# Float picked ids placed over their int32 buffer, and the dense features fed to the first layer through a separate load and the z transpose step

A Trainium2 kernel in raw Bass, reviewed for correctness before it was run.

## The reference

~~~python
import numpy as np
import jax
import jax.numpy as jnp
def _softmax(x, axis=-1):
    return jax.nn.softmax(x, axis=axis)
def _gelu(x):
    return jax.nn.gelu(x, approximate=True)
def _silu(x):
    return jax.nn.silu(x)
def _sigmoid(x):
    return jax.nn.sigmoid(x)
def _layernorm(x, axis=-1, eps=1e-05):
    m = jnp.mean(x, axis=axis, keepdims=True)
    v = jnp.var(x, axis=axis, keepdims=True)
    return (x - m) / jnp.sqrt(v + eps)
def _scatter_add(tgt, idx, src, axis=0):
    return tgt.at[idx].add(src)
def _segment_sum(src, seg, n):
    return jax.ops.segment_sum(src, seg, n)
kernel_name = 'mk_dlrm_tower_d1_rec_r8_be10d7'
def setup_inputs(seed: int=0):
    np.random.seed(seed)
    _w = jnp.asarray
    def _rec_inputs():
        import jax
        import jax.numpy as jnp
        _tk = jax.random.key(seed)
        ids = jnp.stack([jax.random.randint(jax.random.fold_in(_tk, 200 + f), (2048,), 0, v, jnp.int32) for f, v in enumerate([125000, 1000, 12500, 12500, 12500, 12500, 12500, 12500, 12500, 1250, 12500, 12500, 1000, 1000, 1000, 1250, 1000, 1000, 1000, 1250, 1000, 1250, 1000, 1000, 1000, 1000])], axis=1)
        tbl_0 = 0.05 * jax.random.normal(jax.random.fold_in(_tk, 500 + 0), (125000, 128), jnp.float32)
        tbl_1 = 0.05 * jax.random.normal(jax.random.fold_in(_tk, 500 + 1), (1000, 128), jnp.float32)
        tbl_2 = 0.05 * jax.random.normal(jax.random.fold_in(_tk, 500 + 2), (12500, 128), jnp.float32)
        tbl_3 = 0.05 * jax.random.normal(jax.random.fold_in(_tk, 500 + 3), (12500, 128), jnp.float32)
        tbl_4 = 0.05 * jax.random.normal(jax.random.fold_in(_tk, 500 + 4), (12500, 128), jnp.float32)
        tbl_5 = 0.05 * jax.random.normal(jax.random.fold_in(_tk, 500 + 5), (12500, 128), jnp.float32)
        tbl_6 = 0.05 * jax.random.normal(jax.random.fold_in(_tk, 500 + 6), (12500, 128), jnp.float32)
        tbl_7 = 0.05 * jax.random.normal(jax.random.fold_in(_tk, 500 + 7), (12500, 128), jnp.float32)
        tbl_8 = 0.05 * jax.random.normal(jax.random.fold_in(_tk, 500 + 8), (12500, 128), jnp.float32)
        tbl_9 = 0.05 * jax.random.normal(jax.random.fold_in(_tk, 500 + 9), (1250, 128), jnp.float32)
        tbl_10 = 0.05 * jax.random.normal(jax.random.fold_in(_tk, 500 + 10), (12500, 128), jnp.float32)
        tbl_11 = 0.05 * jax.random.normal(jax.random.fold_in(_tk, 500 + 11), (12500, 128), jnp.float32)
        tbl_12 = 0.05 * jax.random.normal(jax.random.fold_in(_tk, 500 + 12), (1000, 128), jnp.float32)
        tbl_13 = 0.05 * jax.random.normal(jax.random.fold_in(_tk, 500 + 13), (1000, 128), jnp.float32)
        tbl_14 = 0.05 * jax.random.normal(jax.random.fold_in(_tk, 500 + 14), (1000, 128), jnp.float32)
        tbl_15 = 0.05 * jax.random.normal(jax.random.fold_in(_tk, 500 + 15), (1250, 128), jnp.float32)
        tbl_16 = 0.05 * jax.random.normal(jax.random.fold_in(_tk, 500 + 16), (1000, 128), jnp.float32)
        tbl_17 = 0.05 * jax.random.normal(jax.random.fold_in(_tk, 500 + 17), (1000, 128), jnp.float32)
        tbl_18 = 0.05 * jax.random.normal(jax.random.fold_in(_tk, 500 + 18), (1000, 128), jnp.float32)
        tbl_19 = 0.05 * jax.random.normal(jax.random.fold_in(_tk, 500 + 19), (1250, 128), jnp.float32)
        tbl_20 = 0.05 * jax.random.normal(jax.random.fold_in(_tk, 500 + 20), (1000, 128), jnp.float32)
        tbl_21 = 0.05 * jax.random.normal(jax.random.fold_in(_tk, 500 + 21), (1250, 128), jnp.float32)
        tbl_22 = 0.05 * jax.random.normal(jax.random.fold_in(_tk, 500 + 22), (1000, 128), jnp.float32)
        tbl_23 = 0.05 * jax.random.normal(jax.random.fold_in(_tk, 500 + 23), (1000, 128), jnp.float32)
        tbl_24 = 0.05 * jax.random.normal(jax.random.fold_in(_tk, 500 + 24), (1000, 128), jnp.float32)
        tbl_25 = 0.05 * jax.random.normal(jax.random.fold_in(_tk, 500 + 25), (1000, 128), jnp.float32)
        _rk = jax.random.fold_in(_tk, 7)
        r_dense_x = -0.000514642 + 1.00011 * jax.random.normal(jax.random.fold_in(_rk, 101), (2048, 128), jnp.float32)
        W_top1 = 0.0456912 * jax.random.normal(jax.random.fold_in(_tk, 801), (479, 512), jnp.float32)
        W_top2 = 0.0441942 * jax.random.normal(jax.random.fold_in(_tk, 802), (512, 256), jnp.float32)
        W_top3 = 0.0625 * jax.random.normal(jax.random.fold_in(_tk, 803), (256, 1), jnp.float32)
        b_top1 = jnp.zeros((512,), jnp.float32)
        b_top2 = jnp.zeros((256,), jnp.float32)
        return (r_dense_x, ids, tbl_0, tbl_1, tbl_2, tbl_3, tbl_4, tbl_5, tbl_6, tbl_7, tbl_8, tbl_9, tbl_10, tbl_11, tbl_12, tbl_13, tbl_14, tbl_15, tbl_16, tbl_17, tbl_18, tbl_19, tbl_20, tbl_21, tbl_22, tbl_23, tbl_24, tbl_25, W_top1, b_top1, W_top2, b_top2, W_top3)
    r_dense_x, ids, tbl_0, tbl_1, tbl_2, tbl_3, tbl_4, tbl_5, tbl_6, tbl_7, tbl_8, tbl_9, tbl_10, tbl_11, tbl_12, tbl_13, tbl_14, tbl_15, tbl_16, tbl_17, tbl_18, tbl_19, tbl_20, tbl_21, tbl_22, tbl_23, tbl_24, tbl_25, W_top1, b_top1, W_top2, b_top2, W_top3 = _rec_inputs()
    def _L0_rec_setup():
        import jax, jax.numpy as jnp
        import numpy as np
        F = 26
        D = 128
        B = 2048
        _TRIU_I, _TRIU_J = np.triu_indices(F + 1, k=1)
        _TRIU_I = jnp.asarray(_TRIU_I)
        _TRIU_J = jnp.asarray(_TRIU_J)
        key = jax.random.key(seed)
        k1, k2 = jax.random.split(key)
        sparse_x = jax.random.normal(k1, (B, F, D), dtype=jnp.float32)
        dense_x = jax.random.normal(k2, (B, D), dtype=jnp.float32)
        return {'sparse_x': sparse_x, 'dense_x': dense_x}
    _L0_rec_all = _L0_rec_setup()
    _L0_rec_in = {k: v for k, v in _L0_rec_all.items() if k in ()}
    del _L0_rec_all
    return {'r_dense_x': r_dense_x, 'ids': ids, 'tbl_0': tbl_0, 'tbl_1': tbl_1, 'tbl_2': tbl_2, 'tbl_3': tbl_3, 'tbl_4': tbl_4, 'tbl_5': tbl_5, 'tbl_6': tbl_6, 'tbl_7': tbl_7, 'tbl_8': tbl_8, 'tbl_9': tbl_9, 'tbl_10': tbl_10, 'tbl_11': tbl_11, 'tbl_12': tbl_12, 'tbl_13': tbl_13, 'tbl_14': tbl_14, 'tbl_15': tbl_15, 'tbl_16': tbl_16, 'tbl_17': tbl_17, 'tbl_18': tbl_18, 'tbl_19': tbl_19, 'tbl_20': tbl_20, 'tbl_21': tbl_21, 'tbl_22': tbl_22, 'tbl_23': tbl_23, 'tbl_24': tbl_24, 'tbl_25': tbl_25, 'W_top1': W_top1, 'b_top1': b_top1, 'W_top2': W_top2, 'b_top2': b_top2, 'W_top3': W_top3}
def reference(r_dense_x, ids, tbl_0, tbl_1, tbl_2, tbl_3, tbl_4, tbl_5, tbl_6, tbl_7, tbl_8, tbl_9, tbl_10, tbl_11, tbl_12, tbl_13, tbl_14, tbl_15, tbl_16, tbl_17, tbl_18, tbl_19, tbl_20, tbl_21, tbl_22, tbl_23, tbl_24, tbl_25, W_top1, b_top1, W_top2, b_top2, W_top3):
    import jax
    import jax.numpy as jnp
    def _L0_rec_ref(sparse_x, dense_x):
        import jax, jax.numpy as jnp
        import numpy as np
        F = 26
        D = 128
        B = 2048
        _TRIU_I, _TRIU_J = np.triu_indices(F + 1, k=1)
        _TRIU_I = jnp.asarray(_TRIU_I)
        _TRIU_J = jnp.asarray(_TRIU_J)
        combined = jnp.concatenate([sparse_x, dense_x[:, None, :]], axis=1)
        interact = jnp.einsum('bfd,bgd->bfg', combined, combined)
        return interact[:, _TRIU_I, _TRIU_J]
    e = jnp.stack([tbl_0[ids[:, 0]], tbl_1[ids[:, 1]], tbl_2[ids[:, 2]], tbl_3[ids[:, 3]], tbl_4[ids[:, 4]], tbl_5[ids[:, 5]], tbl_6[ids[:, 6]], tbl_7[ids[:, 7]], tbl_8[ids[:, 8]], tbl_9[ids[:, 9]], tbl_10[ids[:, 10]], tbl_11[ids[:, 11]], tbl_12[ids[:, 12]], tbl_13[ids[:, 13]], tbl_14[ids[:, 14]], tbl_15[ids[:, 15]], tbl_16[ids[:, 16]], tbl_17[ids[:, 17]], tbl_18[ids[:, 18]], tbl_19[ids[:, 19]], tbl_20[ids[:, 20]], tbl_21[ids[:, 21]], tbl_22[ids[:, 22]], tbl_23[ids[:, 23]], tbl_24[ids[:, 24]], tbl_25[ids[:, 25]]], axis=1)
    z = _L0_rec_ref(e, r_dense_x)
    z = z.reshape(z.shape[0], -1)
    h = jnp.concatenate([z, r_dense_x], axis=1)
    h = jnp.maximum(h @ W_top1 + b_top1, 0.0)
    h = jnp.maximum(h @ W_top2 + b_top2, 0.0)
    y = h @ W_top3
    return y
_drawn_inputs = setup_inputs
def setup_inputs(seed=0):
    import zlib
    import numpy as np
    out = dict(_drawn_inputs(seed))
    spreads = {'b_top1': (0.0, 0.1), 'b_top2': (0.0, 0.1)}
    factors = {}
    for name, (base, spread) in spreads.items():
        noise = np.random.default_rng([zlib.crc32(name.encode()), seed]).standard_normal(out[name].shape)
        drawn = base * np.exp(spread * noise) if base else spread * noise
        out[name] = jnp.asarray(drawn.astype(out[name].dtype))
    for name, factor in factors.items():
        out[name] = (out[name] * factor).astype(out[name].dtype)
    return out
~~~

## The kernel before

This version passed the check below.

~~~python
from contextlib import ExitStack
import concourse.bass as bass
from concourse import mybir
ALU = mybir.AluOpType
ACT = mybir.ActivationFunctionType
F32 = mybir.dt.float32
F32R = mybir.dt.float32r
I32 = mybir.dt.int32
P = 128
SPARSE = 26
FEATS = SPARSE + 1
FPAD = 32
GCOLS = FEATS - 1
D = 128
TILE = 128
TPI = 2
NB = TILE * TPI
QUADS = TILE // 4
STEPS = 4
QPS = QUADS // STEPS
GSN = TPI * STEPS
PICKED = [1, 12, 13, 14, 16, 17, 18, 20]
GATHERED = [f for f in range(SPARSE) if f not in PICKED]
NP_, NGA = len(PICKED), len(GATHERED)
SLOTS = GATHERED + [SPARSE] + PICKED
ROWS, CHUNKS = 125, 8
OH_BUFS = 2
T_GROUPS = [range(g, min(g + 4, NGA + 1)) for g in range(0, NGA + 1, 4)]
NPP, NT = NP_ // 2, len(T_GROUPS)
NGROUPS = NPP + TPI * NT
ORDER = [
    ("pick", 0), ("turn", 0, 0), ("turn", 0, 1), ("pairs", 0), ("pick", 1), ("turn", 0, 2),
    ("pairs", 1), ("turn", 0, 3), ("turn", 0, 4), ("layer", 0), ("pick", 2), ("layer", 1), ("pick", 3),
    ("layer", 2), ("turn", 1, 0), ("turn", 1, 1), ("layer", 3), ("turn", 1, 2), ("turn", 1, 3), ("turn", 1, 4),
    *(("gram", 0, m) for m in range(STEPS)), *(("gram", 1, m) for m in range(STEPS)),
]
BANKED = [e for e in ORDER if e[0] in ("pick", "turn")]
assert NP_ % 2 == 0 and NGROUPS % 2 == 0 and len(BANKED) == NGROUPS
def steps(first):
    return [e for e in ORDER if not (first and e[0] in ("pairs", "layer"))]
def group(*what):
    return BANKED.index(what)
def turned(t):
    return group("turn", t, NT - 1) + 1
def pair_blocks():
    return [
        (1, 0, 0, 16, 16, 11),
        (1, 0, 0, 8, 8, 8),
        (1, 0, 16, 8, 24, 3),
        (3, 8, 0, 4, 4, 4),
        (6, 4, 0, 2, 2, 2),
        (1, 0, 24, 2, 26, 1),
        (13, 2, 0, 1, 1, 1),
    ]
def pair_order():
    def row(f, g):
        f, g = sorted((SLOTS[f], SLOTS[g]))
        return f * (FEATS - 1) - f * (f - 1) // 2 + g - f - 1
    return [row(f0 + n * step + r, g0 + n * step + c)
            for blocks, step, f0, rows, g0, cols in pair_blocks()
            for n in range(blocks) for r in range(rows) for c in range(cols)]
NPAIRS = FEATS * (FEATS - 1) // 2
KC = 4
ZPAD = (KC - 1) * P
def dlrm_tower(nc, dense_x, ids, picked_ids, tables, w1_pairs, w1_dense, b1, w2, b2, w3, out):
    B = dense_x.shape[0]
    ITERS = B // NB
    H1 = w1_pairs.shape[1]
    H2 = w2.shape[1]
    O1, O2 = H1 // P, H2 // P
    with ExitStack() as ctx:
        def sb(name, shape, dt=F32):
            return ctx.enter_context(nc.sbuf_tensor(name, shape, dt))
        def sem(name):
            return ctx.enter_context(nc.semaphore(name))
        idx = [sb(f"idx{t}", [P, SPARSE], I32) for t in range(TPI)]
        emb = [sb(f"emb{t}", [P, NGA + 1, D]) for t in range(TPI)]
        embT_all = sb("embT", [P, TPI, QUADS, 4, FPAD])
        embT = [embT_all[:, t] for t in range(TPI)]
        staged = embT_all.rearrange("p t q s f -> p (t q s f)")[0:ROWS, 0:NP_ * CHUNKS * D].rearrange(
            "p (k x) -> p k x", k=NP_)
        table_hi = sb("table_hi", [P, NP_, CHUNKS, D], F32R)
        table_lo = sb("table_lo", [P, NP_, CHUNKS, D], F32R)
        pids = sb("pids", [P, NP_, NB], I32)
        pidf = sb("pidf", [P, NP_, NB])
        onehot = [sb(f"onehot{k}", [P, CHUNKS, 2, NB], F32R) for k in range(OH_BUFS)]
        row_int = sb("row_int", [P, 1], I32)
        row0 = sb("row0", [P, 1])
        denseT = sb("denseT", [P, NB])
        gram = [sb(f"gram{t}", [P, GCOLS, QUADS]) for t in range(TPI)]
        gramT = sb("gramT", [P, FPAD, FPAD])
        z = [sb(f"z{t}", [P, ZPAD]) for t in range(TPI)]
        zT = sb("zT", [P, KC - 1, NB])
        h1T = sb("h1T", [P, O1, NB])
        h2T = sb("h2T", [P, O2, NB])
        y_row = sb("y_row", [1, NB])
        w1_sb = sb("w1_sb", [P, KC, H1])
        w2_sb = sb("w2_sb", [P, O1, H2])
        w3_sb = sb("w3_sb", [P, O2])
        b1_sb = sb("b1_sb", [P, O1])
        b2_sb = sb("b2_sb", [P, O2])
        ident = sb("ident", [P, P])
        group_ps = [ctx.enter_context(nc.psum_tensor(f"group_ps{k}", [P, 512], F32)) for k in range(2)]
        gram_ps = [ctx.enter_context(nc.psum_tensor(f"gram_ps{k}", [P, 2, 512], F32)) for k in range(2)]
        mlp_ps = ctx.enter_context(nc.psum_tensor("mlp_ps", [P, 1024], F32))
        s_weights = sem("s_weights")
        s_zero = sem("s_zero")
        s_zpad = sem("s_zpad")
        s_ident0 = sem("s_ident0")
        s_ident = sem("s_ident")
        s_rows = sem("s_rows")
        s_row0 = sem("s_row0")
        s_staged = [sem(f"s_staged{k}") for k in range(NP_)]
        s_hi = sem("s_hi")
        s_lo = sem("s_lo")
        s_pids = sem("s_pids")
        s_pidf = sem("s_pidf")
        s_onehot = sem("s_onehot")
        s_ids = [sem(f"s_ids{t}") for t in range(TPI)]
        s_dense = [sem(f"s_dense{t}") for t in range(TPI)]
        s_gathered = [sem(f"s_gathered{t}") for t in range(TPI)]
        s_gathering = sem("s_gathering")
        s_group = sem("s_group")
        s_out = sem("s_out")
        s_gram = sem("s_gram")
        s_gout = sem("s_gout")
        s_gramT = sem("s_gramT")
        s_z = sem("s_z")
        s_zt = sem("s_zt")
        s_zT = sem("s_zT")
        s_h1 = sem("s_h1")
        s_h1T = sem("s_h1T")
        s_h2 = sem("s_h2")
        s_h2T = sem("s_h2T")
        s_y = sem("s_y")
        s_yrow = sem("s_yrow")
        s_stored = sem("s_stored")
        ids_t = ids.rearrange("(n p) f -> n p f", p=TILE)
        dense_t = dense_x.rearrange("(n p) d -> n p d", p=TILE)
        out_t = out.rearrange("(n a b) o -> n a (b o)", a=1, b=NB)
        WEIGHT_LOADS = 7
        block = ctx.enter_context(nc.Block())
        @block.sync
        def _(sp):
            def load_ids(i, t):
                sp.dma_start(idx[t][:], ids_t[i * TPI + t]).then_inc(s_ids[t], 16)
            def load_dense(i, t):
                sp.dma_start(emb[t][:, NGA, :], dense_t[i * TPI + t]).then_inc(s_dense[t], 16)
            def load_pids(i):
                sp.dma_start(pids[:], picked_ids[i].partition_broadcast(P)).then_inc(s_pids, 16)
            def store(i):
                sp.wait_ge(s_yrow, i + 1)
                sp.dma_start(out_t[i], y_row[:]).then_inc(s_stored, 16)
            load_ids(0, 0)
            load_ids(0, 1)
            load_pids(0)
            for k, f in enumerate(PICKED):
                rows = tables[f].rearrange("(p c) d -> p (c d)", c=CHUNKS)
                for p0, p1 in ((0, ROWS // 16 * 16), (ROWS // 16 * 16, ROWS)):
                    sp.dma_start(staged[p0:p1, k, :], rows[p0:p1]).then_inc(s_staged[k], 16)
            load_dense(0, 0)
            load_dense(0, 1)
            sp.dma_start(w1_sb[:, 0:KC - 2, :],
                         w1_pairs[0:(KC - 2) * P].rearrange("(c p) n -> p c n", p=P)).then_inc(s_weights, 16)
            sp.wait_ge(s_zero, 1)
            sp.dma_start(w1_sb[0:NPAIRS - (KC - 2) * P, KC - 2, :], w1_pairs[(KC - 2) * P:NPAIRS]).then_inc(s_weights, 16)
            sp.dma_start(w1_sb[:, KC - 1, :], w1_dense).then_inc(s_weights, 16)
            sp.dma_start(w2_sb[:], w2.rearrange("(c p) n -> p c n", p=P)).then_inc(s_weights, 16)
            with nc.allow_non_contiguous_dma(reason="small vectors"):
                sp.dma_start(w3_sb[:], w3.rearrange("(c p) n -> p (c n)", p=P)).then_inc(s_weights, 16)
                sp.dma_start(b1_sb[:], b1.rearrange("(c p) -> p c", p=P)).then_inc(s_weights, 16)
                sp.dma_start(b2_sb[:], b2.rearrange("(c p) -> p c", p=P)).then_inc(s_weights, 16)
            def refill(i, first):
                sp.wait_ge(s_pidf, i)
                load_pids(i)
                for t in range(TPI):
                    sp.wait_ge(s_gathered[t], i * (16 * NGA))
                    load_ids(i, t)
                    sp.wait_ge(s_group, i * NGROUPS + (turned(t) - NGROUPS))
                    load_dense(i, t)
                if not first:
                    store(i - 2)
            refill(1, True)
            with sp.Fori(2, ITERS) as i:
                refill(i, False)
            store(ITERS - 2)
            store(ITERS - 1)
            sp.wait_ge(s_stored, 16 * ITERS)
        @block.gpsimd
        def _(pool):
            nc.gpsimd.iota(row_int[:], pattern=[[0, 1]], base=0, channel_multiplier=-CHUNKS).then_inc(s_rows, 1)
            nc.gpsimd.memset(ident[:], 0.0).then_inc(s_ident0, 1)
            pool.wait_ge(s_ident0, 1)
            nc.gpsimd.affine_select(out=ident[:], in_=ident[:], compare_op=ALU.not_equal, fill=1.0, base=0,
                                    pattern=[[-1, P]], channel_multiplier=1).then_inc(s_ident, 1)
            def gathers(i, first):
                for t in range(TPI):
                    pool.wait_ge(s_ids[t], i * 16 + 16)
                    if not first:
                        pool.wait_ge(s_group, i * NGROUPS + (turned(t) - NGROUPS))
                    pool.sem_inc(s_gathering, 1)
                    for n, f in enumerate(GATHERED):
                        nc.gpsimd.indirect_dma_start(
                            out=emb[t][:, n, :], out_offset=None, in_=tables[f],
                            in_offset=bass.IndirectOffsetOnAxis(ap=idx[t][:, f:f + 1], axis=0),
                        ).then_inc(s_gathered[t], 16)
            gathers(0, True)
            with pool.Fori(1, ITERS) as i:
                gathers(i, False)
        @block.tensor
        def _(pe):
            pe.wait_ge(s_ident, 1)
            def wait_bank(i, n, first):
                if not (first and n < 2):
                    pe.wait_ge(s_out, i * NGROUPS + (n - 1))
            def pick(i, k, first):
                n = group("pick", k)
                wait_bank(i, n, first)
                if first:
                    pe.wait_ge(s_lo, 2 * k + 2)
                pe.wait_ge(s_onehot, i * NPP + k + 1)
                for g in range(2):
                    for part in (table_hi, table_lo):
                        for c in range(CHUNKS):
                            mm = pe.matmul(group_ps[n % 2][:, g * NB:(g + 1) * NB], part[0:ROWS, 2 * k + g, c, :],
                                           onehot[k % OH_BUFS][0:ROWS, c, g, :],
                                           start=(part is table_hi and c == 0),
                                           stop=(part is table_lo and c == CHUNKS - 1))
                mm.then_inc(s_group, 1)
            def turn(i, t, g, first):
                n = group("turn", t, g)
                if g == 0:
                    pe.wait_ge(s_gathered[t], i * (16 * NGA) + 16 * NGA)
                    pe.wait_ge(s_dense[t], i * 16 + 16)
                wait_bank(i, n, first)
                for k, f in enumerate(T_GROUPS[g]):
                    mm = pe.transpose(group_ps[n % 2][:, k * P:(k + 1) * P], emb[t][:, f, :], ident[:])
                mm.then_inc(s_group, 1)
            def gram_step(i, t, m, first):
                if m == 0:
                    pe.wait_ge(s_out, i * NGROUPS + max(turned(t), group("pick", NPP - 1) + 1))
                n = t * STEPS + m
                if not (first and n < 2):
                    pe.wait_ge(s_gout, i * GSN + (n - 1))
                for k in range(QPS):
                    q = m * QPS + k
                    bank = gram_ps[n % 2][:, k // 4, (k % 4) * 4 * GCOLS:(k % 4 + 1) * 4 * GCOLS]
                    mm = pe.matmul(bank, embT[t][:, q, :, :].rearrange("d s f -> d (s f)"),
                                   embT[t][:, q, :, 1:1 + GCOLS], start=True, stop=True)
                mm.then_inc(s_gram, 1)
            def pairs(i, t):
                pe.wait_ge(s_z, i * TPI + t + 1)
                if t > 0:
                    pe.wait_ge(s_zT, i * TPI + t)
                for c in range(KC - 1):
                    mm = pe.transpose(mlp_ps[:, c * P:(c + 1) * P], z[t][:, c * P:(c + 1) * P], ident[:])
                mm.then_inc(s_zt, 1)
            def layer1(i, half, first):
                if half == 0:
                    pe.wait_ge(s_zT, i * TPI + TPI)
                elif not first:
                    pe.wait_ge(s_yrow, i)
                for o in range(half * O1 // 2, (half + 1) * O1 // 2):
                    for c in range(KC):
                        rhs = zT[:, c, :] if c < KC - 1 else denseT[:]
                        mm = pe.matmul(mlp_ps[:, o * NB:(o + 1) * NB], w1_sb[:, c, o * P:(o + 1) * P], rhs,
                                       start=(c == 0), stop=(c == KC - 1))
                mm.then_inc(s_h1, 1)
            def layer2(i):
                pe.wait_ge(s_h1T, i * 2 + 2)
                for o in range(O2):
                    for c in range(O1):
                        mm = pe.matmul(mlp_ps[:, o * NB:(o + 1) * NB], w2_sb[:, c, o * P:(o + 1) * P], h1T[:, c, :],
                                       start=(c == 0), stop=(c == O1 - 1))
                mm.then_inc(s_h2, 1)
            def layer3(i):
                pe.wait_ge(s_h2T, i + 1)
                for c in range(O2):
                    mm = pe.matmul(mlp_ps[0:1, 512:512 + NB], w3_sb[:, c:c + 1], h2T[:, c, :],
                                   start=(c == 0), stop=(c == O2 - 1))
                mm.then_inc(s_y, 1)
            def layer(i, step, first):
                if step < 2:
                    layer1(i, step, first)
                elif step == 2:
                    layer2(i)
                else:
                    layer3(i)
            def iteration(i, before, first_mlp=False):
                first = before is None
                for kind, *what in steps(first):
                    if kind == "pick":
                        pick(i, *what, first)
                    elif kind == "turn":
                        turn(i, *what, first)
                    elif kind == "gram":
                        gram_step(i, *what, first)
                    elif kind == "pairs":
                        pairs(before, *what)
                    else:
                        layer(before, *what, first_mlp)
            iteration(0, None)
            pe.wait_ge(s_zpad, TPI)
            pe.wait_ge(s_weights, 16 * WEIGHT_LOADS)
            iteration(1, 0, True)
            with pe.Fori(2, ITERS) as i:
                iteration(i, i - 1)
            for t in range(TPI):
                pairs(ITERS - 1, t)
            for step in range(4):
                layer(ITERS - 1, step, False)
        def gram_view(t, s, m):
            return gram[t][32 * s:32 * s + FPAD, :, m * QPS:(m + 1) * QPS].rearrange("f g (h q) -> f h q g", h=2)
        def gram_block(n, s):
            return gram_ps[n % 2][32 * s:32 * s + FPAD, :, 0:16 * GCOLS].rearrange(
                "f h (q s g) -> f s h q g", s=4, g=GCOLS)[:, s]
        @block.scalar
        def _(act):
            def copy(o, x):
                return nc.scalar.activation(o, x, ACT.Copy)
            def convert_ids(i):
                act.wait_ge(s_pids, i * 16 + 16)
                nc.scalar.activation(pidf[:], pids[:], ACT.Identity, bias=row0[:, 0:1]).then_inc(s_pidf, 1)
            act.wait_ge(s_row0, 1)
            convert_ids(0)
            for k in range(NP_):
                act.wait_ge(s_staged[k], 32)
                copy(table_hi[0:ROWS, k].rearrange("p c d -> p (c d)"), staged[:, k, :]).then_inc(s_hi, 1)
            act.wait_ge(s_zero, 1 + TPI)
            def take_picked(i, k, first):
                n = group("pick", k)
                act.wait_ge(s_group, i * NGROUPS + n + 1)
                if k == 0 and not first:
                    act.wait_ge(s_gram, i * GSN)
                slot = NGA + 1 + 2 * k
                src = group_ps[n % 2].rearrange("d (f t s q) -> d t f s q", f=2, t=TPI, s=4)
                for t in range(TPI):
                    last = copy(embT[t][:, :, :, slot:slot + 2].rearrange("d q s f -> d f s q"), src[:, t])
                last.then_inc(s_out, 1)
            def take_turned(i, t, g, first):
                n = group("turn", t, g)
                act.wait_ge(s_group, i * NGROUPS + n + 1)
                if g == 0 and not first:
                    act.wait_ge(s_gram, i * GSN + (STEPS * (t + 1) - GSN))
                slots = T_GROUPS[g]
                k = len(slots)
                last = copy(embT[t][:, :, :, slots[0]:slots[0] + k].rearrange("d q s f -> d f s q"),
                            group_ps[n % 2][:, 0:k * P].rearrange("d (f s q) -> d f s q", f=k, s=4))
                if NGA in slots:
                    if not first:
                        act.wait_ge(s_h1, i * 2)
                    last = copy(denseT[:, t * TILE:(t + 1) * TILE], group_ps[n % 2][:, (k - 1) * P:k * P])
                last.then_inc(s_out, 1)
            def take_gram(i, t, m, first):
                n = t * STEPS + m
                act.wait_ge(s_gram, i * GSN + n + 1)
                if m == 0 and not first:
                    act.wait_ge(s_gramT, i * TPI + (t + 1 - TPI))
                for s in range(4):
                    last = copy(gram_view(t, s, m), gram_block(n, s))
                last.then_inc(s_gout, 1)
            def hidden1(i, half):
                act.wait_ge(s_h1, i * 2 + half + 1)
                for o in range(half * O1 // 2, (half + 1) * O1 // 2):
                    last = nc.scalar.activation(h1T[:, o, :], mlp_ps[:, o * NB:(o + 1) * NB], ACT.Relu,
                                                bias=b1_sb[:, o:o + 1])
                last.then_inc(s_h1T, 1)
            def hidden2(i):
                act.wait_ge(s_h2, i + 1)
                for o in range(O2):
                    last = nc.scalar.activation(h2T[:, o, :], mlp_ps[:, o * NB:(o + 1) * NB], ACT.Relu,
                                                bias=b2_sb[:, o:o + 1])
                last.then_inc(s_h2T, 1)
            def y_out(i, first):
                act.wait_ge(s_y, i + 1)
                if not first:
                    act.wait_ge(s_stored, i * 16)
                copy(y_row[:], mlp_ps[0:1, 512:512 + NB]).then_inc(s_yrow, 1)
            def layer(i, step, first):
                if step < 2:
                    hidden1(i, step)
                elif step == 2:
                    hidden2(i)
                else:
                    y_out(i, first)
            def iteration(i, before, first_mlp=False, last=False):
                first = before is None
                for kind, *what in steps(first):
                    if kind == "pick":
                        take_picked(i, *what, first)
                    elif kind == "turn":
                        take_turned(i, *what, first)
                    elif kind == "gram":
                        if what == [0, 0] and not last:
                            act.wait_ge(s_onehot, i * NPP + NPP)
                            convert_ids(i + 1)
                        take_gram(i, *what, first)
                    elif kind == "layer":
                        layer(before, *what, first_mlp)
            iteration(0, None)
            act.wait_ge(s_weights, 16 * WEIGHT_LOADS)
            iteration(1, 0, True)
            with act.Fori(2, ITERS - 1) as i:
                iteration(i, i - 1)
            iteration(ITERS - 1, ITERS - 2, last=True)
            for step in range(4):
                layer(ITERS - 1, step, False)
        def block_view(blocks, step, f0, rows, g0, cols):
            at = (g0 - 1) * FPAD + f0
            if blocks == 1:
                v = gramT[:, g0 - 1:g0 - 1 + cols, f0:f0 + rows].rearrange("p (n g) f -> p n g f", n=1)
            else:
                flat = gramT.rearrange("p g f -> p (g f)")
                v = flat[:, at:at + blocks * step * (FPAD + 1)].rearrange("p (n x) -> p n x", n=blocks)
                v = v[:, :, 0:cols * FPAD].rearrange("p n (g f) -> p n g f", f=FPAD)[:, :, :, 0:rows]
            return v.rearrange("p n g f -> p n f g")
        @block.vector
        def _(dve):
            copy = nc.vector.tensor_copy
            dve.wait_ge(s_rows, 1)
            copy(row0[:], row_int[:]).then_inc(s_row0, 1)
            nc.vector.memset(w1_sb[64:P, KC - 2, :], 0.0).then_inc(s_zero, 1)
            for t in range(TPI):
                nc.vector.memset(z[t][:, NPAIRS:ZPAD], 0.0).then_inc(s_zpad, 1)
            def one_hot(i, k, first):
                if k == 0:
                    dve.wait_ge(s_pidf, i + 1)
                if not (first and k < OH_BUFS):
                    n = (group("pick", k - OH_BUFS) if k >= OH_BUFS
                         else group("pick", k - OH_BUFS + NPP) - NGROUPS)
                    dve.wait_ge(s_group, i * NGROUPS + (n + 1))
                for c in range(CHUNKS):
                    last = nc.vector.tensor_scalar(
                        onehot[k % OH_BUFS][0:ROWS, c].rearrange("p g b -> p (g b)"),
                        pidf[0:ROWS, 2 * k:2 * k + 2, :].rearrange("p g b -> p (g b)"), float(c), None, ALU.is_equal)
                last.then_inc(s_onehot, 1)
            for k in range(OH_BUFS):
                one_hot(0, k, True)
            for k in range(NP_):
                dve.wait_ge(s_hi, k + 1)
                nc.vector.tensor_tensor(table_lo[0:ROWS, k].rearrange("p c d -> p (c d)"), staged[:, k, :],
                                        table_hi[0:ROWS, k].rearrange("p c d -> p (c d)"),
                                        ALU.subtract).then_inc(s_lo, 1)
            dve.wait_ge(s_lo, NP_)
            for t in range(TPI):
                nc.vector.memset(embT[t][:, :, :, FEATS:FPAD], 0.0).then_inc(s_zero, 1)
            def compress(i, t, first):
                dve.wait_ge(s_gout, i * GSN + STEPS * (t + 1))
                if not (first and t == 0):
                    dve.wait_ge(s_z, i * TPI + t)
                nc.vector.transpose(gramT[:, 0:GCOLS, :].rearrange("p g f -> p (g f)"),
                                    gram[t].rearrange("p g q -> p (g q)")).then_inc(s_gramT, 1)
                dve.wait_ge(s_gramT, i * TPI + t + 1)
                if not first:
                    dve.wait_ge(s_zt, i * TPI + (t + 1 - TPI))
                at = 0
                for blocks, step, f0, rows, g0, cols in pair_blocks():
                    n = blocks * rows * cols
                    last = copy(z[t][:, at:at + n].rearrange("p (n r c) -> p n r c", n=blocks, r=rows),
                                block_view(blocks, step, f0, rows, g0, cols))
                    at += n
                last.then_inc(s_z, 1)
            def pairs_out(i, t, first):
                dve.wait_ge(s_zt, i * TPI + t + 1)
                if t == 0 and not first:
                    dve.wait_ge(s_h1, i * 2)
                copy(zT[:, :, t * TILE:(t + 1) * TILE],
                     mlp_ps[:, 0:(KC - 1) * P].rearrange("p (c b) -> p c b", c=KC - 1)).then_inc(s_zT, 1)
            def iteration(i, before, first_mlp=False, last=False):
                first = before is None
                for kind, *what in steps(first):
                    if kind == "pick" and what[0] + OH_BUFS < NPP:
                        one_hot(i, what[0] + OH_BUFS, first)
                    elif kind == "pairs":
                        pairs_out(before, *what, first_mlp)
                    elif kind == "gram" and what[1] == STEPS - 1:
                        compress(i, what[0], first)
                        if what[0] == 0 and not last:
                            for k in range(OH_BUFS):
                                one_hot(i + 1, k, False)
            iteration(0, None)
            iteration(1, 0, True)
            with dve.Fori(2, ITERS - 1) as i:
                iteration(i, i - 1)
            iteration(ITERS - 1, ITERS - 2, last=True)
            for t in range(TPI):
                pairs_out(ITERS - 1, t, False)
def kernel(**inputs):
    import numpy as np
    import concourse.bacc as bacc
    from concourse.bass_utils import run_bass_kernel_spmd
    nc = bacc.Bacc("TRN2", target_bir_lowering=False, num_devices=1)
    w1 = np.asarray(inputs["W_top1"])
    arrays = {
        "dense_x": inputs["r_dense_x"], "ids": inputs["ids"],
        "picked_ids": np.asarray(inputs["ids"]).reshape(-1, NB, SPARSE)[:, :, PICKED].transpose(0, 2, 1),
        **{f"tbl_{f}": inputs[f"tbl_{f}"] for f in range(SPARSE)},
        "w1_pairs": w1[np.array(pair_order())], "w1_dense": w1[NPAIRS:],
        "b1": inputs["b_top1"], "w2": inputs["W_top2"], "b2": inputs["b_top2"], "w3": inputs["W_top3"],
    }
    arrays = {k: np.ascontiguousarray(v) for k, v in arrays.items()}
    ap = {k: nc.dram_tensor(k, v.shape, mybir.dt.from_np(v.dtype), kind="ExternalInput").ap()
          for k, v in arrays.items()}
    out = nc.dram_tensor("y", (arrays["ids"].shape[0], 1), F32, kind="ExternalOutput").ap()
    dlrm_tower(nc, ap["dense_x"], ap["ids"], ap["picked_ids"], [ap[f"tbl_{f}"] for f in range(SPARSE)],
               ap["w1_pairs"], ap["w1_dense"], ap["b1"], ap["w2"], ap["b2"], ap["w3"], out)
    r = run_bass_kernel_spmd(nc, [arrays], core_ids=[0])
    return r.results[0]["y"]
~~~

## The change

The change frees SBUF and takes work off ScalarE. The float picked ids become a bitcast view of the int32 buffer and are converted in place, so the 8 KiB per partition of `pidf` goes away. The dense rows for layer 1 are loaded a second time into small `dense` tiles, which PE transposes beside `z` in `pairs`. One VectorE copy then evacuates all four K-chunks into `zT`, so `denseT`, its ScalarE copy and its wait on `s_h1` are removed.

~~~diff
--- before.py
+++ after.py
@@ -81,17 +81,17 @@
             "p (k x) -> p k x", k=NP_)
         table_hi = sb("table_hi", [P, NP_, CHUNKS, D], F32R)
         table_lo = sb("table_lo", [P, NP_, CHUNKS, D], F32R)
         pids = sb("pids", [P, NP_, NB], I32)
-        pidf = sb("pidf", [P, NP_, NB])
+        pidf = pids.bitcast(F32)
         onehot = [sb(f"onehot{k}", [P, CHUNKS, 2, NB], F32R) for k in range(OH_BUFS)]
         row_int = sb("row_int", [P, 1], I32)
         row0 = sb("row0", [P, 1])
-        denseT = sb("denseT", [P, NB])
+        dense = [sb(f"dense{t}", [P, D]) for t in range(TPI)]
         gram = [sb(f"gram{t}", [P, GCOLS, QUADS]) for t in range(TPI)]
         gramT = sb("gramT", [P, FPAD, FPAD])
         z = [sb(f"z{t}", [P, ZPAD]) for t in range(TPI)]
-        zT = sb("zT", [P, KC - 1, NB])
+        zT = sb("zT", [P, KC, NB])
         h1T = sb("h1T", [P, O1, NB])
         h2T = sb("h2T", [P, O2, NB])
         y_row = sb("y_row", [1, NB])
         w1_sb = sb("w1_sb", [P, KC, H1])
@@ -117,8 +117,9 @@
         s_pidf = sem("s_pidf")
         s_onehot = sem("s_onehot")
         s_ids = [sem(f"s_ids{t}") for t in range(TPI)]
         s_dense = [sem(f"s_dense{t}") for t in range(TPI)]
+        s_dense1 = [sem(f"s_dense1{t}") for t in range(TPI)]
         s_gathered = [sem(f"s_gathered{t}") for t in range(TPI)]
         s_gathering = sem("s_gathering")
         s_group = sem("s_group")
         s_out = sem("s_out")
@@ -145,8 +146,10 @@
             def load_ids(i, t):
                 sp.dma_start(idx[t][:], ids_t[i * TPI + t]).then_inc(s_ids[t], 16)
             def load_dense(i, t):
                 sp.dma_start(emb[t][:, NGA, :], dense_t[i * TPI + t]).then_inc(s_dense[t], 16)
+            def load_dense1(i, t):
+                sp.dma_start(dense[t][:], dense_t[i * TPI + t]).then_inc(s_dense1[t], 16)
             def load_pids(i):
                 sp.dma_start(pids[:], picked_ids[i].partition_broadcast(P)).then_inc(s_pids, 16)
             def store(i):
                 sp.wait_ge(s_yrow, i + 1)
@@ -170,20 +173,28 @@
                 sp.dma_start(w3_sb[:], w3.rearrange("(c p) n -> p (c n)", p=P)).then_inc(s_weights, 16)
                 sp.dma_start(b1_sb[:], b1.rearrange("(c p) -> p c", p=P)).then_inc(s_weights, 16)
                 sp.dma_start(b2_sb[:], b2.rearrange("(c p) -> p c", p=P)).then_inc(s_weights, 16)
             def refill(i, first):
-                sp.wait_ge(s_pidf, i)
+                sp.wait_ge(s_onehot, i * NPP)
                 load_pids(i)
                 for t in range(TPI):
                     sp.wait_ge(s_gathered[t], i * (16 * NGA))
                     load_ids(i, t)
                     sp.wait_ge(s_group, i * NGROUPS + (turned(t) - NGROUPS))
                     load_dense(i, t)
                 if not first:
+                    for t in range(TPI):
+                        sp.wait_ge(s_zt, i * TPI + (t + 1 - 2 * TPI))
+                        load_dense1(i - 1, t)
                     store(i - 2)
+            for t in range(TPI):
+                load_dense1(0, t)
             refill(1, True)
             with sp.Fori(2, ITERS) as i:
                 refill(i, False)
+            for t in range(TPI):
+                sp.wait_ge(s_zt, (ITERS - 2) * TPI + t + 1)
+                load_dense1(ITERS - 1, t)
             store(ITERS - 2)
             store(ITERS - 1)
             sp.wait_ge(s_stored, 16 * ITERS)
         @block.gpsimd
@@ -251,20 +262,21 @@
             def pairs(i, t):
                 pe.wait_ge(s_z, i * TPI + t + 1)
                 if t > 0:
                     pe.wait_ge(s_zT, i * TPI + t)
-                for c in range(KC - 1):
-                    mm = pe.transpose(mlp_ps[:, c * P:(c + 1) * P], z[t][:, c * P:(c + 1) * P], ident[:])
+                pe.wait_ge(s_dense1[t], i * 16 + 16)
+                for c in range(KC):
+                    rows = z[t][:, c * P:(c + 1) * P] if c < KC - 1 else dense[t][:]
+                    mm = pe.transpose(mlp_ps[:, c * P:(c + 1) * P], rows, ident[:])
                 mm.then_inc(s_zt, 1)
             def layer1(i, half, first):
                 if half == 0:
                     pe.wait_ge(s_zT, i * TPI + TPI)
                 elif not first:
                     pe.wait_ge(s_yrow, i)
                 for o in range(half * O1 // 2, (half + 1) * O1 // 2):
                     for c in range(KC):
-                        rhs = zT[:, c, :] if c < KC - 1 else denseT[:]
-                        mm = pe.matmul(mlp_ps[:, o * NB:(o + 1) * NB], w1_sb[:, c, o * P:(o + 1) * P], rhs,
+                        mm = pe.matmul(mlp_ps[:, o * NB:(o + 1) * NB], w1_sb[:, c, o * P:(o + 1) * P], zT[:, c, :],
                                        start=(c == 0), stop=(c == KC - 1))
                 mm.then_inc(s_h1, 1)
             def layer2(i):
                 pe.wait_ge(s_h1T, i * 2 + 2)
@@ -345,12 +357,8 @@
                 slots = T_GROUPS[g]
                 k = len(slots)
                 last = copy(embT[t][:, :, :, slots[0]:slots[0] + k].rearrange("d q s f -> d f s q"),
                             group_ps[n % 2][:, 0:k * P].rearrange("d (f s q) -> d f s q", f=k, s=4))
-                if NGA in slots:
-                    if not first:
-                        act.wait_ge(s_h1, i * 2)
-                    last = copy(denseT[:, t * TILE:(t + 1) * TILE], group_ps[n % 2][:, (k - 1) * P:k * P])
                 last.then_inc(s_out, 1)
             def take_gram(i, t, m, first):
                 n = t * STEPS + m
                 act.wait_ge(s_gram, i * GSN + n + 1)
@@ -391,9 +399,8 @@
                     elif kind == "turn":
                         take_turned(i, *what, first)
                     elif kind == "gram":
                         if what == [0, 0] and not last:
-                            act.wait_ge(s_onehot, i * NPP + NPP)
                             convert_ids(i + 1)
                         take_gram(i, *what, first)
                     elif kind == "layer":
                         layer(before, *what, first_mlp)
@@ -464,9 +471,9 @@
                 dve.wait_ge(s_zt, i * TPI + t + 1)
                 if t == 0 and not first:
                     dve.wait_ge(s_h1, i * 2)
                 copy(zT[:, :, t * TILE:(t + 1) * TILE],
-                     mlp_ps[:, 0:(KC - 1) * P].rearrange("p (c b) -> p c b", c=KC - 1)).then_inc(s_zT, 1)
+                     mlp_ps[:, 0:KC * P].rearrange("p (c b) -> p c b", c=KC)).then_inc(s_zT, 1)
             def iteration(i, before, first_mlp=False, last=False):
                 first = before is None
                 for kind, *what in steps(first):
                     if kind == "pick" and what[0] + OH_BUFS < NPP:
~~~

## The check

The check is the build for the chip, then a run in the instruction-level simulator with its race detector on. The run must end, and the outputs must be finite and agree with the reference within bounds. The ways it can end:

A. it passes
B. a data race: two accesses to the same memory (SBUF, PSUM or DRAM) that nothing orders, a PSUM bank conflict among them
C. a semaphore race: a wait that different increments can meet, or an increment or clear that is not ordered with a wait and can change what the wait sees
D. deadlock or hang: instructions wait on each other for ever, whether the build finds the cycle, the simulator stops, or the run times out
E. NaN or inf turns up in an output or on the way
F. wrong values: finite, but they differ from the reference by more than the check allows
G. a read of memory that was never written or still holds another tile's data, or an access out of bounds
H. the build refuses the kernel: no space, an operand or instruction that the hardware rules do not allow, or a check of the builder such as low-precision accumulation
I. the chip stops the program with an error

## The review, before the run

**In-place ids (`pidf = pids.bitcast(F32)`).** One buffer now has three users.
- The SP DMA writes it, ScalarE rewrites it in `convert_ids`, and VectorE reads it in `one_hot`.
- `load_pids(i)` now waits `s_onehot >= i * NPP`. Each iteration makes NPP = 4 increments: k = 0 and 1 at the end of the previous iteration's first gram tile, k = 2 and 3 at picks 0 and 1. So 4i means every one-hot of trip i-1 has read the buffer.
- VectorE cannot run ahead and meet that count early, because `one_hot(i, 0)` waits `s_pidf >= i + 1`, which needs the new load.
- The removed `act.wait_ge(s_onehot, i * NPP + NPP)` is replaced by the chain `s_onehot` → SP → DMA → `s_pids` → ScalarE.
- Both dtypes have 4 bytes, so the in-place activation keeps element addresses.

**Deadlock through the later load.** `convert_ids(i+1)` in ScalarE's trip i needs `load_pids(i+1)`.
- That load needs `one_hot(i, 3)`, which waits only for PE's pick 1 of trip i. This comes before any gram.
- SP must first finish `refill(i)`, whose last wait is `s_yrow >= i - 1`, met in trip i-1. There is no cycle.

**New `dense[t]`.** SP writes it and PE reads it in `pairs`.
- `pe.wait_ge(s_dense1[t], i * 16 + 16)` orders the read.
- Reuse waits `s_zt >= i * TPI + (t + 1 - 2 * TPI)`. At i = 2 this is 1 and 2, exactly `pairs(0, 0)` and `pairs(0, 1)`. The increment sits on the last transpose, which is the one that reads `dense[t]`.
- Load 0 comes before `refill(1, True)`. Trips 2 to 7 load 1 to 6. The tail waits 13 and 14 and loads 7. That makes eight loads for eight waits, and never two in flight on one semaphore.
- PE's `pairs(i-1, t)` in trip i needs `refill(i)`. All of its waits before that load are met by trip i-1: one-hots, gathers, `turned(1)` and `s_zt` of i-2.

**`mlp_ps`.** `pairs` now fills columns 0 to 511, which is exactly bank 0; layer 3 stays in bank 1.
- The previous bank 0 readers are `hidden1` half 0 and `hidden2`. They are behind `s_h1T` and `s_h2T`, on which PE waited in layers 2 and 3.
- The second tile's transposes wait for `s_zT`, and layer 1 half 0 waits `s_zT >= i * TPI + TPI`. PE and VectorE do not overlap in that bank.

**`zT`.** It is now [P, 4, 256]. The copy's source and destination are both [128, 4, 128].
- `pairs_out` waits `s_h1 >= i * 2` before overwriting, which covers the new fourth chunk because layer 1 reads all chunks before those increments.
- Dropping ScalarE's own `s_h1` wait is safe: it guarded `denseT` alone. `hidden1` still waits for `s_h1`, and `embT` reuse is guarded by `s_gram`.

**Layout and numerics.** Transposed `dense` has batch in the columns, in the same order as transposed `z`, and chunk 3 still meets `w1_dense`. The fp32 transpose against `ident` is the one used before, so values should not change. The gram path still loads `emb[t][:, NGA, :]`.

**Space and names.** SBUF use falls by about 7 KiB per partition. Two semaphores are added, and `s_dense10` and `s_dense11` do not collide with `s_dense0` and `s_dense1`. Every partition and element of `dense`, `pids` and `zT` is written before it is read.

**Least trusted place.** `pids.bitcast(F32)` is called on the tensor handle rather than on a sliced access pattern. Handles here already accept `rearrange`, so it probably builds. Next is the detector's handling of the transitive ordering through the DMA, which ordinary happens-before tracking covers.

Chances: A 88%, B 3%, C 1%, D 2%, E 0.5%, F 1%, G 0.5%, H 3.5%, I 0.5%.

Forecast: A

## The result

The version passed the check.

## Which parts matter

Each of these was run through the same check:

- the change without its part at lines 182 to 186 (from `store(i - 2)`) of the kernel before: deadlocked ("DeadlockException: Deadlock detected! / simulate(): machine quiescent with 35 timeline(s) still parked — deadlock: /   core 0 I-1513: parked on SemWait { wait: SyncWait { sync_type: semaphore, id: 129, ant_name: Some("s_group"), wait_mode: sem_ge_imm, wait_value: Some(18), wait_reg: None }, receive_overhead_ns: 8 }")

## Why

**The second dense load is live and its wait holds PE.** With the part at lines 182 to 186 left out, the run deadlocked. By those line numbers the part is the three places that issue `load_dense1`.

The printed wait, `s_group` at 18, fits the counts. NGROUPS is 14. In `iteration(1, 0, True)` PE raises `s_group` to 15, 16 and 17 with pick 0 and two turns. It then enters `pairs(0, 0)` and meets `pe.wait_ge(s_dense1[t], i * 16 + 16)`, which nothing increments any more.

Pick 1 stands after that in PE's order and would have made 18. ScalarE has no work for `pairs`, so it passes straight to `take_picked` for pick 1 and waits for 18. VectorE's own wait for 18 stands behind `pairs_out`, so by code order the printed waiter is ScalarE. The message names one of 35 parked timelines and no engine, so that last step is a reading of the code.

**Reuse of `dense[t]`.** SP waits `s_zt` at `i * TPI + (t + 1 - 2 * TPI)`. At i = 2 this is 1 and 2, the increments of `pairs(0, 0)` and `pairs(0, 1)`. Each increment sits on the last transpose, the one that reads `dense[t]`.

Had the formula used `TPI` in place of `2 * TPI`, SP would wait at i = 2 for 3. That is the increment of `pairs(1, 0)`, which itself waits earlier for the load standing after SP's wait: a cycle. This was not run.

ITERS is 8, so `load_dense1` is issued for 0, for 1 to 6 in the loop, and for 7 in the tail. The tail waits for 13 and 14. It stands before `store(ITERS - 1)`, whose `s_yrow` count of 8 depends on `pairs(7, t)`. Placed after that store, SP would wait for a result that needs SP's own load. This was not run.

**In-place ids.** With `pidf = pids.bitcast(F32)`, the DMA must not land until VectorE has read the floats. `sp.wait_ge(s_onehot, i * NPP)` gives that: four increments for each iteration's ids, the fourth on the last instruction of their last one-hot. The old `sp.wait_ge(s_pidf, i)` was met as soon as ScalarE had converted, before those reads; left unchanged it would have let the load overwrite them. This was not run.

ScalarE's dropped wait on `s_onehot` is now implied: `convert_ids` waits for `s_pids`, whose DMA was issued behind `s_onehot`. The needed one-hots come before the gram entries in `ORDER`, and SP's waits ahead of that load are met in earlier trips or the prologue, so the longer chain closes no cycle.

**Bank 0 of `mlp_ps` and `zT`.** `pairs` now fills columns 0 to 511, exactly one bank. `hidden1` and `hidden2` read that bank earlier, and PE waited on `s_h1T` and `s_h2T` in layers 2 and 3 before the next `pairs`. Inside an iteration `s_zT` separates the two tiles.

The dense chunk of `zT` needs no new guard, because VectorE's existing `dve.wait_ge(s_h1, i * 2)` covers every chunk layer 1 reads. The removed ScalarE wait on `s_h1` guarded only `denseT`.

**What stays open.** No run left out the `s_zt` waits alone, kept the old `s_pidf` wait, or tested the new fourth chunk apart. Those points rest on the code and on the full version passing with the race detector on.

## On a chip

`convert_ids` now reads int32 and writes fp32 over the same bytes in one ScalarE instruction. The Trainium skill's page "VectorE: DVE Perf Modes" reports trouble only for partial overlap on VectorE, so for an exact overlap on ScalarE nothing shown settles the chip's behaviour.

## The review in hindsight

The forecast was right. The deciding steps were the two chains worked out with numbers: `load_pids` behind `s_onehot` with no cycle back through ScalarE, and "Load 0 comes before `refill(1, True)`. Trips 2 to 7 load 1 to 6. The tail waits 13 and 14 and loads 7."

The run without those loads agrees with the second: PE's new wait was one that stops the machine when unmet, and the full version, with eight loads for eight waits, passed. The least trusted place, `pids.bitcast(F32)` on the handle, built.

One thin spot: the review said that all waits in `refill(i)` before the new load are met by trip i-1, but did not say why the tail load must stand before the last store. The order in the code is right.

## What to carry to other kernels

When two buffers are merged into one, move the refill's wait from the conversion to the last reader of the converted data, and check that the longer chain needs nothing that the engine waiting for the refill does after that wait. When a new load feeds an existing step, count loads against waits over prologue, loop and tail, since a missing increment can deadlock the run. The first wait a deadlock message prints may be downstream: look for what the engine that should raise that semaphore meets earlier in its own order.
